# Node passes: whole-table loads of x and skip kept in SBUF, a deeper vector pipeline, and re-peeled loops in the node and edge passes

A Trainium2 kernel in raw Bass, reviewed for correctness before it was run.

## The reference

~~~python
import numpy as np
import jax
import jax.numpy as jnp
def _softmax(x, axis=-1):
    return jax.nn.softmax(x, axis=axis)
def _gelu(x):
    return jax.nn.gelu(x, approximate=True)
def _silu(x):
    return jax.nn.silu(x)
def _sigmoid(x):
    return jax.nn.sigmoid(x)
def _layernorm(x, axis=-1, eps=1e-05):
    m = jnp.mean(x, axis=axis, keepdims=True)
    v = jnp.var(x, axis=axis, keepdims=True)
    return (x - m) / jnp.sqrt(v + eps)
def _scatter_add(tgt, idx, src, axis=0):
    return tgt.at[idx].add(src)
def _segment_sum(src, seg, n):
    return jax.ops.segment_sum(src, seg, n)
kernel_name = 'mk_gnn_ffn_d1_gnn_r32_a14cb3'
def setup_inputs(seed: int=0):
    np.random.seed(seed)
    _w = jnp.asarray
    def _rec_inputs():
        import jax
        import jax.numpy as jnp
        _gk = jax.random.key(seed)
        x = -0.0003713 + 1 * jax.random.normal(jax.random.fold_in(_gk, 1), (3125, 256), jnp.float32)
        src = jax.random.randint(jax.random.fold_in(_gk, 2), (50000,), 0, 3125, jnp.int32)
        dst = jax.random.randint(jax.random.fold_in(_gk, 3), (50000,), 0, 3125, jnp.int32)
        _o = jnp.argsort(dst, stable=True)
        src = src[_o]
        dst = dst[_o]
        edge_attr_194 = 0.000189139 + 1.00015 * jax.random.normal(jax.random.fold_in(_gk, 11), (50000, 194), jnp.float32)
        return (x, src, dst, edge_attr_194)
    x, src, dst, edge_attr_194 = _rec_inputs()
    def _L0_gnn_setup():
        import jax, jax.numpy as jnp
        import numpy as np
        N = 50000
        E = 250000
        IN = 256
        OUT = 256
        H = 4
        C = OUT // H
        MSG = 128
        TIME = 64
        ED = MSG + TIME + 2
        def _glorot(k, shape):
            return (jax.random.normal(k, shape, jnp.float32) / np.sqrt(shape[0])).astype(jnp.float32)
        def _tconv(x, src, dst, edge_attr, Wq, bq, Wk, bk, Wv, bv, We, Ws, bs):
            n = x.shape[0]
            q = (x @ Wq + bq).reshape(n, H, C)
            k = (x @ Wk + bk).reshape(n, H, C)
            v = (x @ Wv + bv).reshape(n, H, C)
            e = (edge_attr @ We).reshape(-1, H, C)
            kj = k[src] + e
            vj = v[src] + e
            logits = jnp.einsum('ehc,ehc->eh', q[dst], kj) / np.sqrt(C)
            m = jax.lax.stop_gradient(jax.ops.segment_max(logits, dst, num_segments=n))
            ex = jnp.exp(logits - m[dst])
            denom = jax.ops.segment_sum(ex, dst, num_segments=n)
            a = ex / (denom[dst] + 1e-16)
            agg = jax.ops.segment_sum(vj * a[:, :, None], dst, num_segments=n)
            return agg.reshape(n, H * C) + x @ Ws + bs
        ks = jax.random.split(jax.random.key(seed), 16)
        z = lambda: jnp.zeros((H * C,), jnp.float32)
        inp = {'x': jax.random.normal(ks[0], (N, IN), jnp.float32), 'edge_index': jax.random.randint(ks[1], (2, E), 0, N), 'edge_attr': jax.random.normal(ks[2], (E, ED), jnp.float32), 'Wq1': _glorot(ks[3], (IN, H * C)), 'bq1': z(), 'Wk1': _glorot(ks[4], (IN, H * C)), 'bk1': z(), 'Wv1': _glorot(ks[5], (IN, H * C)), 'bv1': z(), 'We1': _glorot(ks[6], (ED, H * C)), 'Ws1': _glorot(ks[7], (IN, H * C)), 'bs1': z(), 'Wq2': _glorot(ks[8], (OUT, H * C)), 'bq2': z(), 'Wk2': _glorot(ks[9], (OUT, H * C)), 'bk2': z(), 'Wv2': _glorot(ks[10], (OUT, H * C)), 'bv2': z(), 'We2': _glorot(ks[11], (ED, H * C)), 'Ws2': _glorot(ks[12], (OUT, H * C)), 'bs2': z()}
        return inp
    _L0_gnn_all = _L0_gnn_setup()
    _L0_gnn_in = {k: v for k, v in _L0_gnn_all.items() if k in ('Wq1', 'bq1', 'Wk1', 'bk1', 'Wv1', 'bv1', 'We1', 'Ws1', 'bs1', 'Wq2', 'bq2', 'Wk2', 'bk2', 'Wv2', 'bv2', 'We2', 'Ws2', 'bs2')}
    del _L0_gnn_all
    def _L0_ffn_setup():
        import jax, jax.numpy as jnp
        import numpy as np
        B, S, D, E, H, K = (4, 128, 256, 8, 512, 2)
        key = jax.random.key(seed)
        ks = jax.random.split(key, 6)
        x = jax.random.normal(ks[0], (B, S, D), jnp.float32)
        Wg = jax.random.normal(ks[1], (D, E), jnp.float32) * 0.02
        bg = jnp.zeros((E,), jnp.float32)
        W1 = jax.random.normal(ks[2], (E, D, H), jnp.float32) * 0.02
        b1 = jnp.zeros((E, H), jnp.float32)
        W2 = jax.random.normal(ks[3], (E, H, D), jnp.float32) * 0.02
        b2 = jnp.zeros((E, D), jnp.float32)
        return {'x': x, 'Wg': Wg, 'bg': bg, 'W1': W1, 'b1': b1, 'W2': W2, 'b2': b2}
    _L0_ffn_all = _L0_ffn_setup()
    _L0_ffn_in = {k: v for k, v in _L0_ffn_all.items() if k in ('Wg', 'bg', 'W1', 'b1', 'W2', 'b2')}
    del _L0_ffn_all
    return {'x': x, 'src': src, 'dst': dst, 'edge_attr_194': edge_attr_194, 'L0_gnn_Wq1': _L0_gnn_in['Wq1'], 'L0_gnn_bq1': _L0_gnn_in['bq1'], 'L0_gnn_Wk1': _L0_gnn_in['Wk1'], 'L0_gnn_bk1': _L0_gnn_in['bk1'], 'L0_gnn_Wv1': _L0_gnn_in['Wv1'], 'L0_gnn_bv1': _L0_gnn_in['bv1'], 'L0_gnn_We1': _L0_gnn_in['We1'], 'L0_gnn_Ws1': _L0_gnn_in['Ws1'], 'L0_gnn_bs1': _L0_gnn_in['bs1'], 'L0_gnn_Wq2': _L0_gnn_in['Wq2'], 'L0_gnn_bq2': _L0_gnn_in['bq2'], 'L0_gnn_Wk2': _L0_gnn_in['Wk2'], 'L0_gnn_bk2': _L0_gnn_in['bk2'], 'L0_gnn_Wv2': _L0_gnn_in['Wv2'], 'L0_gnn_bv2': _L0_gnn_in['bv2'], 'L0_gnn_We2': _L0_gnn_in['We2'], 'L0_gnn_Ws2': _L0_gnn_in['Ws2'], 'L0_gnn_bs2': _L0_gnn_in['bs2'], 'L0_ffn_Wg': _L0_ffn_in['Wg'], 'L0_ffn_bg': _L0_ffn_in['bg'], 'L0_ffn_W1': _L0_ffn_in['W1'], 'L0_ffn_b1': _L0_ffn_in['b1'], 'L0_ffn_W2': _L0_ffn_in['W2'], 'L0_ffn_b2': _L0_ffn_in['b2']}
def reference(x, src, dst, edge_attr_194, L0_gnn_Wq1, L0_gnn_bq1, L0_gnn_Wk1, L0_gnn_bk1, L0_gnn_Wv1, L0_gnn_bv1, L0_gnn_We1, L0_gnn_Ws1, L0_gnn_bs1, L0_gnn_Wq2, L0_gnn_bq2, L0_gnn_Wk2, L0_gnn_bk2, L0_gnn_Wv2, L0_gnn_bv2, L0_gnn_We2, L0_gnn_Ws2, L0_gnn_bs2, L0_ffn_Wg, L0_ffn_bg, L0_ffn_W1, L0_ffn_b1, L0_ffn_W2, L0_ffn_b2):
    import jax
    import jax.numpy as jnp
    def _L0_gnn_ref(x, edge_index, edge_attr, Wq1, bq1, Wk1, bk1, Wv1, bv1, We1, Ws1, bs1, Wq2, bq2, Wk2, bk2, Wv2, bv2, We2, Ws2, bs2):
        import jax, jax.numpy as jnp
        import numpy as np
        N = 50000
        E = 250000
        IN = 256
        OUT = 256
        H = 4
        C = OUT // H
        MSG = 128
        TIME = 64
        ED = MSG + TIME + 2
        def _glorot(k, shape):
            return (jax.random.normal(k, shape, jnp.float32) / np.sqrt(shape[0])).astype(jnp.float32)
        def _tconv(x, src, dst, edge_attr, Wq, bq, Wk, bk, Wv, bv, We, Ws, bs):
            n = x.shape[0]
            q = (x @ Wq + bq).reshape(n, H, C)
            k = (x @ Wk + bk).reshape(n, H, C)
            v = (x @ Wv + bv).reshape(n, H, C)
            e = (edge_attr @ We).reshape(-1, H, C)
            kj = k[src] + e
            vj = v[src] + e
            logits = jnp.einsum('ehc,ehc->eh', q[dst], kj) / np.sqrt(C)
            m = jax.lax.stop_gradient(jax.ops.segment_max(logits, dst, num_segments=n))
            ex = jnp.exp(logits - m[dst])
            denom = jax.ops.segment_sum(ex, dst, num_segments=n)
            a = ex / (denom[dst] + 1e-16)
            agg = jax.ops.segment_sum(vj * a[:, :, None], dst, num_segments=n)
            return agg.reshape(n, H * C) + x @ Ws + bs
        src, dst = (edge_index[0], edge_index[1])
        h = jax.nn.relu(_tconv(x, src, dst, edge_attr, Wq1, bq1, Wk1, bk1, Wv1, bv1, We1, Ws1, bs1))
        return _tconv(h, src, dst, edge_attr, Wq2, bq2, Wk2, bk2, Wv2, bv2, We2, Ws2, bs2)
    def _L0_ffn_ref(x, Wg, bg, W1, b1, W2, b2):
        import jax, jax.numpy as jnp
        import numpy as np
        B, S, D, E, H, K = (4, 128, 256, 8, 512, 2)
        Bv, Sv, Dv = x.shape
        gate_scores = x @ Wg + bg
        _, idx = jax.lax.top_k(gate_scores, K)
        mask = jax.nn.one_hot(idx, E, dtype=x.dtype).sum(axis=-2)
        xf = x.reshape(-1, Dv)
        mf = mask.reshape(-1, E)
        h = jax.nn.gelu(jnp.einsum('td,edh->teh', xf, W1) + b1[None], approximate=False)
        y = jnp.einsum('teh,ehd->ted', h, W2) + b2[None]
        out = jnp.einsum('ted,te->td', y, mf)
        return out.reshape(Bv, Sv, Dv)
    edge_index = jnp.stack([src, dst])
    x = x + _L0_gnn_ref(_layernorm(x, axis=-1), edge_index, edge_attr_194, L0_gnn_Wq1, L0_gnn_bq1, L0_gnn_Wk1, L0_gnn_bk1, L0_gnn_Wv1, L0_gnn_bv1, L0_gnn_We1, L0_gnn_Ws1, L0_gnn_bs1, L0_gnn_Wq2, L0_gnn_bq2, L0_gnn_Wk2, L0_gnn_bk2, L0_gnn_Wv2, L0_gnn_bv2, L0_gnn_We2, L0_gnn_Ws2, L0_gnn_bs2)
    x = x + _L0_ffn_ref(_layernorm(x, axis=-1)[None], L0_ffn_Wg, L0_ffn_bg, L0_ffn_W1, L0_ffn_b1, L0_ffn_W2, L0_ffn_b2)[0]
    return x
_drawn_inputs = setup_inputs
def setup_inputs(seed=0):
    import zlib
    import numpy as np
    out = dict(_drawn_inputs(seed))
    spreads = {'L0_gnn_bq1': (0.0, 0.1),
     'L0_gnn_bk1': (0.0, 0.8),
     'L0_gnn_bv1': (0.0, 0.1),
     'L0_gnn_bs1': (0.0, 0.1),
     'L0_gnn_bq2': (0.0, 0.1),
     'L0_gnn_bk2': (0.0, 0.8),
     'L0_gnn_bv2': (0.0, 0.1),
     'L0_gnn_bs2': (0.0, 0.1),
     'L0_ffn_bg': (0.0, 0.1),
     'L0_ffn_b1': (0.0, 0.339),
     'L0_ffn_b2': (0.0, 0.1)}
    factors = {}
    for name, (base, spread) in spreads.items():
        noise = np.random.default_rng([zlib.crc32(name.encode()), seed]).standard_normal(out[name].shape)
        drawn = base * np.exp(spread * noise) if base else spread * noise
        out[name] = jnp.asarray(drawn.astype(out[name].dtype))
    for name, factor in factors.items():
        out[name] = (out[name] * factor).astype(out[name].dtype)
    return out
~~~

## The kernel before

This version passed the check below.

Parts that the change does not touch are left out, as marked.

~~~python
from contextlib import ExitStack
import numpy as np
import concourse.bass as bass
from concourse import mybir
from concourse.alu_op_type import AluOpType as ALU
P = 128
N, D, H, C = 3125, 256, 4, 64
NB = -(-N // P)
NP = NB * P
E_REAL, ED = 50000, 194
G = 14
PAIRS = G // 2
T = 392
HALVES = T // G
EDGES = T * P
ED0, ED1 = P, ED - P
HW = C + 1
ROW = H * HW + H
MAXAT = H * HW
SLOT = 4 + 2 * D
KAT, VAT = 4, 4 + D
NULL = EDGES
CH, CR = 4, T // 4
XN, XD, XH = 8, 256, 512
HC = XH // P
GT = 5
GN = GT * P
LOW = -1e30
INV = 1.0 / 8.0
EPS = 1e-5
ACT = mybir.ActivationFunctionType
AX = mybir.AxisListType
# ... lines 33 to 37 left out
class Chain:
    def __init__(self, eng, sem, passed=None):
        self.eng, self.sem, self.passed, self.base, self.n = eng, sem, passed, 0, 0
    def after(self, ins, alone=False):
        ins.then_inc(self.sem, 1)
        self.n += 1
        if alone:
            wait_alone(self.eng, self.sem, self.base + self.n, self.passed)
        else:
            self.eng.wait_ge(self.sem, self.base + self.n)
def wait_alone(eng, sem, value, passed):
    eng.wait_ge(sem, value)
    eng.sem_inc(passed, 1)
def kernel_program(nc, a):
    with ExitStack() as ctx:
        dram = lambda name, shape: nc.dram_tensor(name, shape, F32, kind="Internal").ap()
        tables = {"kv": dram("kv_table", (NP, 2 * D)), "q": dram("q_table", (NP, D)),
                  "skip": dram("skip_table", (NP, D)), "part": dram("partials", (EDGES + 1 + T, ROW))}
        keep = lambda name, shape, dt=F32: ctx.enter_context(nc.sbuf_tensor(name, shape, dt))
# ... lines 57 to 80 left out
def setup(nc, a, tables, k):
    with ExitStack() as ctx:
        sb = lambda name, shape, dt=F32: ctx.enter_context(nc.sbuf_tensor("su_" + name, shape, dt))
        sem = lambda name: ctx.enter_context(nc.semaphore("su_" + name))
# ... lines 85 to 90 left out
        U = 8
# ... lines 92 to 100 left out
        ps = ctx.enter_context(nc.psum_tensor("su_ps", [P, 512], F32))
        ps2 = ctx.enter_context(nc.psum_tensor("su_ps2", [P, 512], F32))
        ps3 = ctx.enter_context(nc.psum_tensor("su_ps3", [P, 512], F32))
# ... lines 104 to 107 left out
        def _(sp):
            sp.dma_start(dcol[:], a["dst_cols"]).then_inc(s_in, 16)
            for h in range(H):
                sp.dma_start(drow[h * G:(h + 1) * G], a["dst"].rearrange("(u t e) -> t u e", t=G, e=P)
                             ).then_inc(s_in, 16)
            sp.dma_start(dlb[:], a["dst_last"][None, :].to_broadcast([CR, T])).then_inc(s_in, 16)
            sp.dma_start(dlc[:], a["dst_last_cols"]).then_inc(s_in, 16)
            sp.dma_start(dl4[:], a["dst_last"][None, :].to_broadcast([H, T])).then_inc(s_in, 16)
            sp.wait_ge(s_null, 2)
            sp.dma_start(tables["part"][NULL:NULL + 1], null[:]).then_inc(s_nulled, 16)
            sp.wait_ge(s_nulled, 16)
        @block.gpsimd
# ... lines 120 to 137 left out
        def _(v):
            c = Chain(v, s_v)
            nc.vector.memset(null[:, 0:MAXAT], 0.0).then_inc(s_null, 1)
            nc.vector.memset(null[:, MAXAT:ROW], LOW).then_inc(s_null, 1)
            c.after(nc.vector.memset(zero[:], 0.0))
            v.wait_ge(s_in, 16 * 8)
            c.after(nc.vector.tensor_copy(k["dst_col"][:], dcol[:]))
            c.after(nc.vector.tensor_single_scalar(lo_i[:], dcol[:], P - 1, ALU.bitwise_and))
# ... lines 146 to 149 left out
            c.after(nc.vector.tensor_copy(iota_b[:], iota_p[:]))
            nc.vector.tensor_tensor(hot_hi[:], hi[:].unsqueeze(2).to_broadcast([P, T, NB]),
                                    iota_p[:, None, 0:NB].to_broadcast([P, T, NB]), ALU.is_equal
                                    ).then_inc(s_hot, 1)
            for i in range(U):
                nc.vector.tensor_scalar(hot_lo[:, i], iota_b[:], lo[:, i:i + 1], None, ALU.is_equal
                                        ).then_inc(s_hot, 1)
            with v.Fori(1, T // U) as it:
                for i in range(U):
                    v.wait_ge(s_mm, it * U + (i - U + 1))
                    nc.vector.tensor_scalar(hot_lo[:, i], iota_b[:], lo[:, ds(it * U + i, 1)], None, ALU.is_equal
                                            ).then_inc(s_hot, 1)
            c.after(nc.vector.memset(k["new_fwd"][:], 0.0))
            c.after(nc.vector.memset(k["new_bwd"][:], 0.0))
            c.after(nc.vector.tensor_tensor(k["new_fwd"][:, :, 1:P], drow[:, :, 1:P], drow[:, :, 0:P - 1],
                                            ALU.not_equal))
            c.after(nc.vector.tensor_scalar(k["new_fwd"][:], k["new_fwd"][:], LOW, None, ALU.mult))
            c.after(nc.vector.tensor_copy(k["new_bwd"][:, :, 1:P], k["new_fwd"][:, :, P - 1:0:-1]))
            dl_b = dlb[:, None, :].to_broadcast([CR, CH, T])
            dl_c = dlc[:].unsqueeze(2).to_broadcast([CR, CH, T])
            same = hot_hi[0:CR].rearrange("p t n -> p (t n)")[:, 0:CH * T].rearrange("p (c t) -> p c t", c=CH)
# ... lines 171 to 174 left out
            c.after(nc.vector.tensor_tensor(k["chain_new"][:, 1:T], dl4[:, 1:T], dl4[:, 0:T - 1], ALU.not_equal))
            c.after(nc.vector.tensor_scalar(k["chain_new"][:], k["chain_new"][:], LOW, None, ALU.mult))
            nc.vector.tensor_copy(cnt[:], ps[:, 0:NB]).then_inc(s_cnt, 1)
            v.wait_ge(s_cum, 2)
            c.after(nc.vector.tensor_copy(tot[:], ps3[:, 0:NB]))
            c.after(nc.vector.tensor_tensor_scan(off[:], tot[:], zero[:], 0.0, ALU.add, ALU.add))
            c.after(nc.vector.tensor_tensor(off[:], off[:], tot[:], ALU.subtract))
            c.after(nc.vector.tensor_tensor(cum[:], ps2[:, 0:NB], off[:], ALU.add))
            v.wait_ge(s_cnt, 1)
            c.after(nc.vector.tensor_scalar(g1[:], cnt[:], 0.0, None, ALU.is_gt))
            c.after(nc.vector.tensor_scalar(t1[:], cum[:], -1.0, None, ALU.add))
            c.after(nc.vector.tensor_copy(ti[:], t1[:]))
            c.after(nc.vector.tensor_scalar(t1[:], t1[:], -float(NULL), None, ALU.add))
            c.after(nc.vector.tensor_tensor(t1[:], t1[:], g1[:], ALU.mult))
            c.after(nc.vector.tensor_scalar(t1[:], t1[:], float(NULL), None, ALU.add))
            c.after(nc.vector.tensor_copy(k["row_end"][:], t1[:]))
            c.after(nc.vector.tensor_scalar(t2[:], cum[:], -1.0, 0.0, ALU.add, ALU.max))
            c.after(nc.vector.tensor_copy(ti[:], t2[:]))
            c.after(nc.vector.tensor_single_scalar(ti[:], ti[:], 7, ALU.arith_shift_right))
# ... lines 194 to 198 left out
            c.after(nc.vector.tensor_tensor(t2[:], t2[:], tf[:], ALU.mult))
            c.after(nc.vector.tensor_scalar(t2[:], t2[:], float(NULL), None, ALU.add))
            c.after(nc.vector.tensor_copy(k["row_before"][:], t2[:]))
        @block.tensor
        def _(te):
            def count(n, i):
                te.wait_ge(s_hot, n + 2)
                hi_rows = hot_hi[:, n] if isinstance(n, int) else hot_hi[:, ds(n, 1)].rearrange("p t n -> p (t n)")
                nc.tensor.matmul(ps[:, 0:NB], hot_lo[:, i], hi_rows, start=first(n), stop=last(n)).then_inc(s_mm, 1)
            first = lambda n: isinstance(n, int) and n == 0
            last = lambda n: isinstance(n, int) and n == T - 1
            for i in range(U):
                count(i, i)
            with te.Fori(1, T // U - 1) as it:
                for i in range(U):
                    count(it * U + i, i)
            for i in range(U):
                count(T - U + i, i)
            te.wait_ge(s_cnt, 1)
            nc.tensor.matmul(ps2[:, 0:NB], tri[:], cnt[:], start=True, stop=True).then_inc(s_cum, 1)
            nc.tensor.matmul(ps3[:, 0:NB], ones[:], cnt[:], start=True, stop=True).then_inc(s_cum, 1)
def each(eng, step):
    step(0, 0, 1)
    with eng.Fori(0, (NB - 1) // 2) as it:
        step(it * 2 + 1, 1, it + 1)
        step(it * 2 + 2, 0, it + 2)
def later(j):
    return not isinstance(j, int) or j >= 2
def block_of(ap, j):
    if isinstance(j, int):
        return ap[:, j]
    return ap[:, ds(j, 1)].rearrange("p o d -> p (o d)")
def rows_of(table, j):
    return table[ds(j * P, P)] if not isinstance(j, int) else table[j * P:(j + 1) * P]
def node_blocks(nc, a, tables, k, kind):
    gather, proj, norm = kind != "first", kind != "last", kind != "middle"
    layer = 1 if kind == "first" else 2
    with ExitStack() as ctx:
        sb = lambda name, shape, dt=F32: ctx.enter_context(nc.sbuf_tensor(kind + "_" + name, shape, dt))
        sem = lambda name: ctx.enter_context(nc.semaphore(kind + "_" + name))
        ps_turn = ctx.enter_context(nc.psum_tensor(kind + "_turn", [P, 2, 512], F32))
        ps_out = ctx.enter_context(nc.psum_tensor(kind + "_out", [P, 2, 2, 512], F32))
        z, zT = sb("z", [P, 2, D]), sb("zT", [P, 2, 2, P])
        s_w, s_vec, s_z, s_turn, s_zT, s_mm, s_out = (
            sem(n) for n in ("weights", "vec", "z", "turned", "zT", "products", "outs"))
        s_in = [sem(f"in{i}") for i in range(2)]
        s_passed, s_ppassed = sem("passed"), sem("ppassed")
        if gather:
            skip, part = sb("skip", [P, 2, D]), sb("part", [P, 2, 2, ROW])
            idx = sb("idx", [P, 2, 2], U32)
            mx, dm, sc = sb("mx", [P, H]), sb("dm", [P, 2, H]), sb("sc", [P, 2, H])
            scaled, den = sb("scaled", [P, 2, H, HW]), sb("den", [P, H])
            joined = sb("joined", [P, D])
            s_idx, s_dm, s_sc = sem("idx"), sem("dm"), sem("sc")
            s_part = [sem(f"part{i}") for i in range(2)]
        if norm:
            xin = sb("x", [P, 2, D])
            stats, mv, rs, std = sb("stats", [P, 6]), sb("mv", [P, 2]), sb("rs", [P, 1]), sb("std", [P, 1])
            s_var, s_std = sem("var"), sem("std")
        if proj:
            w, bias = sb("w", [P, 2, 4 * D]), sb("bias", [P, 4 * D])
            outs = sb("outs", [P, 2, 4 * D])
            s_st = [sem(f"stored{i}") for i in range(2)]
        else:
            wg, bg, b2 = sb("wg", [P, 2, XN]), sb("bg", [P, XN]), sb("b2", [XN, D])
            sco, top = sb("sco", [P, XN]), sb("top", [P, 8])
            at_i, at_f, iota = sb("at_i", [P, 8], U32), sb("at_f", [P, 8]), sb("iota", [P, XN])
            hit, gT = sb("hit", [P, 2, XN]), sb("gT", [XN, P])
            s_iota, s_gate, s_hit, s_hitT, s_gT, s_mb, s_x1 = (
                sem(n) for n in ("iota", "gvec", "hit", "hitT", "gT", "maskb2", "x1"))
        loads = 16 * (int(norm) + int(gather))
        block = ctx.enter_context(nc.Block())
        @block.sync
        def _(sp):
            if proj:
                sp.dma_start(w[:], a[f"w{layer}"].rearrange("(c p) n -> p c n", p=P)).then_inc(s_w, 16)
                sp.dma_start(bias[:], a[f"bias{layer}"][None, :].to_broadcast([P, 4 * D])).then_inc(s_w, 16)
            else:
                sp.dma_start(wg[:], a["wg"].rearrange("(c p) n -> p c n", p=P)).then_inc(s_w, 16)
                sp.dma_start(bg[:], a["bg"][None, :].to_broadcast([P, XN])).then_inc(s_w, 16)
                sp.dma_start(b2[:], a["b2"]).then_inc(s_w, 16)
            def load(j, s):
                if norm:
                    sp.dma_start(xin[:, s], rows_of(a["x"], j)).then_inc(s_in[s], 16)
                if gather:
                    sp.dma_start(skip[:, s], rows_of(tables["skip"], j)).then_inc(s_in[s], 16)
            def store(j, s):
                sp.wait_ge(s_out, j + 1)
                for t, c0, c1 in (("kv", 0, 2 * D), ("q", 2 * D, 3 * D), ("skip", 3 * D, 4 * D)):
                    sp.dma_start(rows_of(tables[t], j), outs[:, s, c0:c1]).then_inc(s_st[s], 16)
            load(0, 0)
            load(1, 1)
            if proj:
                store(0, 0)
            with sp.Fori(0, (NB - 1) // 2 - 1) as it:
                sp.wait_ge(s_z, it * 2 + 1)
                load(it * 2 + 2, 0)
                if proj:
                    store(it * 2 + 1, 1)
                sp.wait_ge(s_z, it * 2 + 2)
                load(it * 2 + 3, 1)
                if proj:
                    store(it * 2 + 2, 0)
            sp.wait_ge(s_z, NB - 2)
            load(NB - 1, 0)
            if proj:
                store(NB - 2, 1)
                store(NB - 1, 0)
                sp.wait_ge(s_st[0], 48 * (NB // 2 + 1))
                sp.wait_ge(s_st[1], 48 * (NB // 2))
        @block.gpsimd
        def _(pool):
            if kind == "last":
                nc.gpsimd.iota(iota[:], pattern=[[1, XN]], base=0, channel_multiplier=0,
                               allow_small_or_imprecise_dtypes=True).then_inc(s_iota, 1)
            if gather:
                def step(j, s, use):
                    if later(j):
                        pool.wait_ge(s_z, j - 1)
                    col = slice(j, j + 1) if isinstance(j, int) else ds(j, 1)
                    nc.gpsimd.tensor_copy(idx[:, s, 0:1], k["row_end"][:, col]).then_inc(s_idx, 1)
                    nc.gpsimd.tensor_copy(idx[:, s, 1:2], k["row_before"][:, col]).then_inc(s_idx, 1)
                    wait_alone(pool, s_idx, j * 2 + 2, s_ppassed)
                    for r in range(2):
                        nc.gpsimd.indirect_dma_start(
                            part[:, s, r], None, tables["part"],
                            bass.IndirectOffsetOnAxis(idx[:, s, r:r + 1], 0)).then_inc(s_part[s], 16)
                each(pool, step)
        FRONT = {"first": 3, "middle": 6, "last": 11}[kind]
        BACK = 6
        @block.vector
        def _(v):
            c = Chain(v, s_vec, s_passed)
            def front(j, s, use):
                c.base, c.n = j * FRONT, 0
                v.wait_ge(s_in[s], use * loads)
                if later(j):
                    v.wait_ge(s_turn, j - 1)
                src = xin[:, s] if norm else None
                if gather:
                    v.wait_ge(s_part[s], use * 32)
                    c.after(nc.vector.tensor_tensor(mx[:], part[:, s, 0, MAXAT:ROW], part[:, s, 1, MAXAT:ROW],
                                                    ALU.max))
                    nc.vector.tensor_tensor(dm[:], part[:, s, :, MAXAT:ROW],
                                            mx[:, None, :].to_broadcast([P, 2, H]), ALU.subtract
                                            ).then_inc(s_dm, 1)
                    v.wait_ge(s_sc, j + 1)
                    c.after(nc.vector.tensor_tensor(
                        scaled[:], part[:, s, :, 0:MAXAT].rearrange("p r (h c) -> p r h c", h=H),
                        sc[:].unsqueeze(3).to_broadcast([P, 2, H, HW]), ALU.mult))
                    c.after(nc.vector.tensor_tensor(scaled[:, 0], scaled[:, 0], scaled[:, 1], ALU.add))
                    c.after(nc.vector.tensor_scalar(den[:], scaled[:, 0, :, C], 1e-16, None, ALU.add))
                    c.after(nc.vector.reciprocal(den[:], den[:]))
                    c.after(nc.vector.tensor_tensor(
                        joined[:].rearrange("p (h c) -> p h c", h=H), scaled[:, 0, :, 0:C],
                        den[:].unsqueeze(2).to_broadcast([P, H, C]), ALU.mult))
                    if kind == "middle":
                        nc.vector.tensor_tensor(z[:, s], joined[:], skip[:, s], ALU.add).then_inc(s_z, 1)
                    else:
                        c.after(nc.vector.tensor_tensor(joined[:], joined[:], skip[:, s], ALU.add))
                        src = block_of(k["x1"], j)
                        c.after(nc.vector.tensor_tensor(src, joined[:], xin[:, s], ALU.add), alone=True)
                if kind == "first":
                    wait_alone(v, s_in[s], use * loads, s_passed)
                if norm:
                    c.after(nc.vector.bn_stats(stats[:], src), alone=True)
                    c.after(nc.vector.bn_aggr(mv[:], stats[:]))
                    nc.vector.tensor_scalar(rs[:], mv[:, 1:2], EPS, None, ALU.add).then_inc(s_var, 1)
                    v.wait_ge(s_std, j + 1)
                    c.after(nc.vector.reciprocal(rs[:], std[:]))
                    nc.vector.tensor_scalar(z[:, s], src, mv[:, 0:1], rs[:, 0:1], ALU.subtract, ALU.mult
                                            ).then_inc(s_z, 1)
                assert c.n == FRONT, c.n
            def back_proj(j, s, use):
                v.wait_ge(s_mm, j + 1)
                if later(j):
                    v.wait_ge(s_st[s], (use - 1) * 48)
                nc.vector.tensor_tensor(outs[:, s], ps_out[:, s].rearrange("p b n -> p (b n)"), bias[:], ALU.add
                                        ).then_inc(s_out, 1)
            def back_gate(j, s, use):
                v.wait_ge(s_mm, j + 1)
                g.base, g.n = j * BACK, 0
                g.after(nc.vector.tensor_tensor(sco[:], ps_out[:, s, 0, 0:XN], bg[:], ALU.add), alone=True)
                g.after(nc.vector.max(top[:], sco[:]), alone=True)
                g.after(nc.vector.max_index(at_i[:], top[:], sco[:]))
                g.after(nc.vector.tensor_copy(at_f[:], at_i[:]))
                g.after(nc.vector.tensor_scalar(hit[:, 0], iota[:], at_f[:, 0:1], None, ALU.is_equal))
                g.after(nc.vector.tensor_scalar(hit[:, 1], iota[:], at_f[:, 1:2], None, ALU.is_equal))
                nc.vector.tensor_tensor(block_of(k["gate"], j), hit[:, 0], hit[:, 1], ALU.add)
                nc.vector.tensor_tensor(hit[:, 0], hit[:, 0], hit[:, 1], ALU.add).then_inc(s_hit, 1)
                v.wait_ge(s_hitT, j + 1)
                nc.vector.tensor_copy(gT[:], ps_out[0:XN, s, 0, P:2 * P]).then_inc(s_gT, 1)
                v.wait_ge(s_mb, j + 1)
                nc.vector.tensor_tensor(block_of(k["x1"], j), block_of(k["x1"], j), ps_out[:, s, 1, 0:D], ALU.add
                                        ).then_inc(s_x1, 1)
            v.wait_ge(s_w, 32 if proj else 48)
            if not proj:
                g = Chain(v, s_gate, s_passed)
                v.wait_ge(s_iota, 1)
            back = back_proj if proj else back_gate
            front(0, 0, 1)
            with v.Fori(0, (NB - 1) // 2) as it:
                front(it * 2 + 1, 1, it + 1)
                back(it * 2, 0, it + 1)
                front(it * 2 + 2, 0, it + 2)
                back(it * 2 + 1, 1, it + 1)
            back(NB - 1, 0, NB // 2 + 1)
        @block.scalar
        def _(act):
            def step(j, s, use):
                if gather:
                    act.wait_ge(s_dm, j + 1)
                    nc.scalar.activation(sc[:], dm[:], ACT.Exp, scale=INV).then_inc(s_sc, 1)
                if norm:
                    act.wait_ge(s_var, j + 1)
                    nc.scalar.activation(std[:], rs[:], ACT.Sqrt).then_inc(s_std, 1)
                act.wait_ge(s_turn, j + 1)
                turned = ps_turn[:, s, 0:D].rearrange("p (c n) -> p c n", c=2)
                if kind == "last":
                    nc.scalar.copy(k["xfT"][:, :, ds(j * P, P) if not isinstance(j, int) else slice(0, P)], turned)
                if later(j):
                    act.wait_ge(s_mm, j - 1)
                nc.scalar.activation(zT[:, s], turned, ACT.Relu if kind == "middle" else ACT.Copy
                                     ).then_inc(s_zT, 1)
            each(act, step)
        @block.tensor
        def _(te):
            def turn(j, s):
                te.wait_ge(s_z, j + 1)
                if later(j):
                    te.wait_ge(s_zT, j - 1)
                nc.tensor.transpose(ps_turn[:, s, 0:P], z[:, s, 0:P], k["ident"][:])
                nc.tensor.transpose(ps_turn[:, s, P:D], z[:, s, P:D], k["ident"][:]).then_inc(s_turn, 1)
            def products(j, s, look_back=True):
                te.wait_ge(s_zT, j + 1)
                if look_back:
                    te.wait_ge(s_out if proj else s_x1, j - 1)
                if proj:
                    for b in range(2):
                        for c in range(2):
                            mm = nc.tensor.matmul(ps_out[:, s, b], zT[:, s, c], w[:, c, b * 512:(b + 1) * 512],
                                                  start=(c == 0), stop=(c == 1))
                    mm.then_inc(s_mm, 1)
                else:
                    for c in range(2):
                        mm = nc.tensor.matmul(ps_out[:, s, 0, 0:XN], zT[:, s, c], wg[:, c],
                                              start=(c == 0), stop=(c == 1))
                    mm.then_inc(s_mm, 1)
                    te.wait_ge(s_hit, j + 1)
                    nc.tensor.transpose(ps_out[0:XN, s, 0, P:2 * P], hit[:, 0], k["ident"][:]).then_inc(s_hitT, 1)
                    te.wait_ge(s_gT, j + 1)
                    nc.tensor.matmul(ps_out[:, s, 1, 0:D], gT[:], b2[:], start=True, stop=True).then_inc(s_mb, 1)
            te.wait_ge(s_w, 32 if proj else 48)
            turn(0, 0)
            turn(1, 1)
            products(0, 0, look_back=False)
            with te.Fori(0, (NB - 1) // 2 - 1) as it:
                turn(it * 2 + 2, 0)
                products(it * 2 + 1, 1)
                turn(it * 2 + 3, 1)
                products(it * 2 + 2, 0)
            turn(NB - 1, 0)
            products(NB - 2, 1)
            products(NB - 1, 0)
def edge_pass(nc, a, tables, k, layer):
    with ExitStack() as ctx:
        nm = f"e{layer}_"
        sb = lambda name, shape, dt=F32: ctx.enter_context(nc.sbuf_tensor(nm + name, shape, dt))
        sem = lambda name: ctx.enter_context(nc.semaphore(nm + name))
        ps = lambda name, shape: ctx.enter_context(nc.psum_tensor(nm + name, shape, F32))
# ... lines 469 to 479 left out
        seg = sb("seg", [P, 2, 2, P])
        res = sb("res", [P, 2, G, ROW])
        s_w, s_zero, s_e, s_ee, s_prod, s_lg, s_lT, s_scan, s_mT, s_diff, s_w8, s_seg, s_wv, s_sum, s_res, s_max, s_mcol = (
            sem(n) for n in ("weights", "zeroed", "e", "eInSbuf", "prod", "logits", "turned", "scan", "maxT",
                             "diff", "expw", "seg", "weighted", "sums", "res", "maxBack", "maxcol"))
        s_ld = [sem(f"loaded{i}") for i in range(2)]
        s_tpassed, s_ppassed = sem("tpassed"), sem("ppassed")
        s_dr = [sem(f"drow{i}") for i in range(2)]
        s_g = [sem(f"gathered{i}") for i in range(2)]
        s_st = [sem(f"stored{i}") for i in range(2)]
        block = ctx.enter_context(nc.Block())
        LD = 64
        def stages(eng, stage):
            stage(0, 0, 0, True, False)
            stage(1, 1, 0, True, True)
            with eng.Fori(1, HALVES // 2 - 1) as i:
                stage(i * 2, 0, i, True, True)
                stage(i * 2 + 1, 1, i, True, True)
            last = HALVES // 2 - 1
            stage(HALVES - 2, 0, last, True, True)
            stage(HALVES - 1, 1, last, True, True)
            stage(HALVES, 0, last + 1, False, True)
        def stored(par, half2):
            return half2 - 1 if par == 0 else half2
        def pair_slot(par, p):
            return (PAIRS * par + p) % 2
        def pair_use(par, half2, p):
            return half2 * PAIRS + ((PAIRS * par + p) // 2 + 1)
        @block.sync
        def _(sp):
            w_dram = a[f"we{layer}"]
            sp.wait_ge(s_zero, 2)
            sp.dma_start(we[:, 0], w_dram[0:ED0]).then_inc(s_w, 16)
            sp.dma_start(we[0:ED1, 1], w_dram[ED0:ED]).then_inc(s_w, 16)
            def cols(ap, u, n):
                return ap[:, u * n:(u + 1) * n] if isinstance(u, int) else ap[:, ds(u * n, n)]
            def load(u, par):
                sp.dma_start(ft[:, par, 0], cols(a["ft"][0:ED0], u, G * P)).then_inc(s_ld[par], 16)
                sp.dma_start(ft[0:ED1, par, 1], cols(a["ft"][ED0:ED], u, G * P)).then_inc(s_ld[par], 16)
                sp.dma_start(si[:, par], cols(a["src_cols"], u, G)).then_inc(s_ld[par], 16)
                sp.dma_start(qi[:, par], cols(a["dst_cols"], u, G)).then_inc(s_ld[par], 16)
            def stage(u, par, half2, has_a, has_c):
                if isinstance(u, int) and u == 0:
                    load(0, 0)
                if has_c:
                    sp.wait_ge(s_lg, u * PAIRS)
                if has_a and not (isinstance(u, int) and u == HALVES - 1):
                    load(u + 1, 1 - par)
                if has_a:
                    if not (isinstance(u, int) and u < 2):
                        sp.wait_ge(s_seg, (u - 1) * PAIRS)
                    row = a["dst"][u * G * P:(u + 1) * G * P] if isinstance(u, int) else a["dst"][ds(u * G * P, G * P)]
                    sp.dma_start(drow[:, par], row[None, :].to_broadcast([P, G * P])).then_inc(s_dr[par], 16)
                if has_c:
                    sp.wait_ge(s_res, u * PAIRS)
                    sp.wait_ge(s_mcol, u)
                    lo = (u - 1) * (G * P)
                    rows = tables["part"][lo:lo + G * P] if isinstance(u, int) else tables["part"][ds(lo, G * P)]
                    sp.dma_start(rows.rearrange("(t p) w -> p t w", p=P), res[:, 1 - par]).then_inc(s_st[1 - par], 16)
            stages(sp, stage)
            for i in range(2):
                sp.wait_ge(s_st[i], 16 * (HALVES // 2))
        @block.gpsimd
        def _(pool):
            nc.gpsimd.memset(we[:], 0.0).then_inc(s_zero, 1)
            nc.gpsimd.memset(ft[:, :, 1], 0.0).then_inc(s_zero, 1)
            def stage(u, par, half2, has_a, has_c):
                if not has_a:
                    return
                wait_alone(pool, s_ld[par], half2 * LD + LD, s_ppassed)
                for p in range(PAIRS):
                    slot = pair_slot(par, p)
                    pair = u * PAIRS + p
                    if not isinstance(u, int) or pair >= 2:
                        wait_alone(pool, s_prod, pair - 1, s_ppassed)
                    for i in range(2):
                        nc.gpsimd.indirect_dma_start(
                            qg[:, slot, i], None, tables["q"],
                            bass.IndirectOffsetOnAxis(qi[:, par, 2 * p + i:2 * p + i + 1].bitcast(U32), 0)
                        ).then_inc(s_g[slot], 16)
                    wait_alone(pool, s_ee, pair + 1, s_ppassed)
                    for i in range(2):
                        nc.gpsimd.indirect_dma_start(
                            work[:, par, 2 * p + i, KAT:SLOT], None, tables["kv"],
                            bass.IndirectOffsetOnAxis(si[:, par, 2 * p + i:2 * p + i + 1].bitcast(U32), 0),
                            compute_op=ALU.add).then_inc(s_g[slot], 16)
            stages(pool, stage)
        @block.tensor
        def _(te):
            te.wait_ge(s_w, 32)
            def features(u, par, half2, p):
                pair = u * PAIRS + p
                if not isinstance(u, int) or pair >= 2:
                    te.wait_ge(s_ee, pair - 1)
                for i in range(2):
# ... lines 575 to 579 left out
            def sums(u, par, p):
# ... lines 581 to 589 left out
                mm.then_inc(s_sum, 1)
            def stage(u, par, half2, has_a, has_c):
                if has_a:
                    te.wait_ge(s_ld[par], half2 * LD + LD)
# ... lines 594 to 609 left out
        def _(act):
            def copy_e(u, par, p):
# ... lines 612 to 615 left out
                nc.scalar.copy(
                    work[:, par, 2 * p:2 * p + 2, KAT:SLOT].rearrange("p t (o d) -> p t o d", o=2),
                    ps_e[:, pair_slot(par, p), :, None, :].to_broadcast([P, 2, 2, D])).then_inc(s_ee, 1)
            def stage(u, par, half2, has_a, has_c):
                if has_a:
                    copy_e(u, par, 0)
# ... lines 622 to 638 left out
        def _(v):
# ... lines 640 to 670 left out
            def weigh(u, par, p):
# ... lines 672 to 681 left out
                nc.vector.tensor_tensor(
                    rows[:, :, :, 0:C], work[:, 1 - par, 2 * p:2 * p + 2, VAT:SLOT].rearrange(
                        "p t (h c) -> p t h c", h=H),
                    rows[:, :, :, C:HW].to_broadcast([P, 2, H, C]), ALU.mult).then_inc(s_wv, 1)
            def stage(u, par, half2, has_a, has_c):
                if has_c:
                    maxima(u, par, half2)
# ... lines 689 to 702 left out
def chain_pass(nc, a, tables, k, layer):
    with ExitStack() as ctx:
        nm = f"c{layer}_"
        sb = lambda name, shape, dt=F32: ctx.enter_context(nc.sbuf_tensor(nm + name, shape, dt))
        sem = lambda name: ctx.enter_context(nc.semaphore(nm + name))
        ps = lambda name, shape: ctx.enter_context(nc.psum_tensor(nm + name, shape, F32))
# ... lines 709 to 718 left out
        def _(sp):
            rows = tables["part"][0:EDGES].rearrange("(c r p) w -> p r c w", c=CH, p=P)
            sp.dma_start(last[:], rows[P - 1]).then_inc(s_in, 16)
            sp.wait_ge(s_out, CH)
            sp.wait_ge(s_m, 1)
# ... lines 724 to 727 left out
        def _(te):
            te.wait_ge(s_in, 16)
            for c in range(CH):
                tr = nc.tensor.transpose(ps_t[0:H, c * CR:(c + 1) * CR], last[:, c, MAXAT:ROW],
# ... lines 732 to 775 left out
        def _(act):
# ... lines 777 to 779 left out
            for c in range(CH):
                act.wait_ge(s_o, c + 1)
                nc.scalar.copy(out[:, c, 0:MAXAT], ps_o[0:CR, c % 2, 0:MAXAT]).then_inc(s_out, 1)
def experts(nc, a, k):
    with ExitStack() as ctx:
        sb = lambda name, shape, dt=F32: ctx.enter_context(nc.sbuf_tensor("x_" + name, shape, dt))
        sem = lambda name: ctx.enter_context(nc.semaphore("x_" + name))
        ps = lambda name, shape: ctx.enter_context(nc.psum_tensor("x_" + name, shape, F32))
# ... lines 788 to 795 left out
        block = ctx.enter_context(nc.Block())
        def turns(eng, turn):
            for n in range(2):
                turn(n, n, 0, 0, n)
# ... lines 800 to 807 left out
        def _(sp):
            sp.dma_start(b1[:], a["b1_cols"]).then_inc(s_b1, 16)
            def turn(n, s, use, g, e):
                if not isinstance(n, int):
                    sp.wait_ge(s_y, n * GT - GT)
# ... lines 813 to 819 left out
            sp.dma_start(a["out"][0:full * P].rearrange("(b p) d -> p b d", p=P), k["x1"][:, 0:full]
                         ).then_inc(s_out, 16)
            sp.dma_start(a["out"][full * P:N], k["x1"][0:N - full * P, full]).then_inc(s_out, 16)
            sp.wait_ge(s_out, 32)
        @block.tensor
        def _(te):
            def turn(n, s, use, g, e):
                te.wait_ge(s_wt[s], use * 32 + 32)
                for hc in range(HC):
                    if not isinstance(n, int) or n * HC + hc >= 2:
# ... lines 830 to 847 left out
        def _(act):
            act.wait_ge(s_b1, 16)
            def turn(n, s, use, g, e):
                for hc in range(HC):
                    act.wait_ge(s_h, n * HC + hc + 1)
# ... lines 853 to 859 left out
        def _(v):
            def turn(n, s, use, g, e):
                for b in range(GT):
                    v.wait_ge(s_y, n * GT + b + 1)
# ... lines 864 to 869 left out
                    nc.vector.scalar_tensor_tensor(out=x1, in0=ps_y[:, (s * GT + b) % 2, 0:XD], scalar=m, in1=x1,
                                                   op0=ALU.mult, op1=ALU.add).then_inc(s_acc, 1)
            turns(v, turn)
def kernel(x, src, dst, edge_attr_194, **w):
# ... lines 874 to 896 left out
    aps = {n[3:]: nc.dram_tensor(n, v.shape, mybir.dt.from_np(v.dtype), kind="ExternalInput").ap()
           for n, v in arrays.items()}
    aps["out"] = nc.dram_tensor("out", (N, D), F32, kind="ExternalOutput").ap()
# ... lines 900 to 903 left out
~~~

## The change

The node passes stop loading x and skip one block at a time. Two bulk DMAs per table, blocks 0 to 2 and blocks 3 to 24, fill a full `[P, NB, D]` buffer, and the last pass loads x straight into `k["x1"]` and adds to it in place. With the loads out of the way, the sync engine only stores, and the vector engine runs `front` two blocks ahead of `back` so that it waits less on the other engines. The first blocks are peeled as static steps in `each`, in the tensor loop and in the edge pass's `stages`.

~~~diff
--- before.py
+++ after.py
@@ -218,17 +218,21 @@
             nc.tensor.matmul(ps2[:, 0:NB], tri[:], cnt[:], start=True, stop=True).then_inc(s_cum, 1)
             nc.tensor.matmul(ps3[:, 0:NB], ones[:], cnt[:], start=True, stop=True).then_inc(s_cum, 1)
 def each(eng, step):
     step(0, 0, 1)
-    with eng.Fori(0, (NB - 1) // 2) as it:
+    step(1, 1, 1)
+    step(2, 0, 2)
+    with eng.Fori(1, (NB - 1) // 2) as it:
         step(it * 2 + 1, 1, it + 1)
         step(it * 2 + 2, 0, it + 2)
 def later(j):
     return not isinstance(j, int) or j >= 2
 def block_of(ap, j):
     if isinstance(j, int):
         return ap[:, j]
     return ap[:, ds(j, 1)].rearrange("p o d -> p (o d)")
+def blocks(table):
+    return table.rearrange("(b p) d -> p b d", p=P)
 def rows_of(table, j):
     return table[ds(j * P, P)] if not isinstance(j, int) else table[j * P:(j + 1) * P]
 def node_blocks(nc, a, tables, k, kind):
     gather, proj, norm = kind != "first", kind != "last", kind != "middle"
@@ -243,17 +247,17 @@
             sem(n) for n in ("weights", "vec", "z", "turned", "zT", "products", "outs"))
         s_in = [sem(f"in{i}") for i in range(2)]
         s_passed, s_ppassed = sem("passed"), sem("ppassed")
         if gather:
-            skip, part = sb("skip", [P, 2, D]), sb("part", [P, 2, 2, ROW])
+            skip, part = sb("skip", [P, NB, D]), sb("part", [P, 2, 2, ROW])
             idx = sb("idx", [P, 2, 2], U32)
             mx, dm, sc = sb("mx", [P, H]), sb("dm", [P, 2, H]), sb("sc", [P, 2, H])
             scaled, den = sb("scaled", [P, 2, H, HW]), sb("den", [P, H])
             joined = sb("joined", [P, D])
             s_idx, s_dm, s_sc = sem("idx"), sem("dm"), sem("sc")
             s_part = [sem(f"part{i}") for i in range(2)]
         if norm:
-            xin = sb("x", [P, 2, D])
+            xin = k["x1"] if kind == "last" else sb("x", [P, NB, D])
             stats, mv, rs, std = sb("stats", [P, 6]), sb("mv", [P, 2]), sb("rs", [P, 1]), sb("std", [P, 1])
             s_var, s_std = sem("var"), sem("std")
         if proj:
             w, bias = sb("w", [P, 2, 4 * D]), sb("bias", [P, 4 * D])
@@ -276,35 +280,19 @@
             else:
                 sp.dma_start(wg[:], a["wg"].rearrange("(c p) n -> p c n", p=P)).then_inc(s_w, 16)
                 sp.dma_start(bg[:], a["bg"][None, :].to_broadcast([P, XN])).then_inc(s_w, 16)
                 sp.dma_start(b2[:], a["b2"]).then_inc(s_w, 16)
-            def load(j, s):
+            for part_of, lo, hi in ((0, 0, 3), (1, 3, NB)):
                 if norm:
-                    sp.dma_start(xin[:, s], rows_of(a["x"], j)).then_inc(s_in[s], 16)
+                    sp.dma_start(xin[:, lo:hi], blocks(a["x"])[:, lo:hi]).then_inc(s_in[part_of], 16)
                 if gather:
-                    sp.dma_start(skip[:, s], rows_of(tables["skip"], j)).then_inc(s_in[s], 16)
+                    sp.dma_start(skip[:, lo:hi], blocks(tables["skip"])[:, lo:hi]).then_inc(s_in[part_of], 16)
             def store(j, s):
                 sp.wait_ge(s_out, j + 1)
                 for t, c0, c1 in (("kv", 0, 2 * D), ("q", 2 * D, 3 * D), ("skip", 3 * D, 4 * D)):
                     sp.dma_start(rows_of(tables[t], j), outs[:, s, c0:c1]).then_inc(s_st[s], 16)
-            load(0, 0)
-            load(1, 1)
             if proj:
-                store(0, 0)
-            with sp.Fori(0, (NB - 1) // 2 - 1) as it:
-                sp.wait_ge(s_z, it * 2 + 1)
-                load(it * 2 + 2, 0)
-                if proj:
-                    store(it * 2 + 1, 1)
-                sp.wait_ge(s_z, it * 2 + 2)
-                load(it * 2 + 3, 1)
-                if proj:
-                    store(it * 2 + 2, 0)
-            sp.wait_ge(s_z, NB - 2)
-            load(NB - 1, 0)
-            if proj:
-                store(NB - 2, 1)
-                store(NB - 1, 0)
+                each(sp, lambda j, s, use: store(j, s))
                 sp.wait_ge(s_st[0], 48 * (NB // 2 + 1))
                 sp.wait_ge(s_st[1], 48 * (NB // 2))
         @block.gpsimd
         def _(pool):
@@ -330,12 +318,13 @@
         def _(v):
             c = Chain(v, s_vec, s_passed)
             def front(j, s, use):
                 c.base, c.n = j * FRONT, 0
-                v.wait_ge(s_in[s], use * loads)
+                if isinstance(j, int) and j == 0:
+                    v.wait_ge(s_in[0], loads)
                 if later(j):
                     v.wait_ge(s_turn, j - 1)
-                src = xin[:, s] if norm else None
+                src = block_of(xin, j) if norm else None
                 if gather:
                     v.wait_ge(s_part[s], use * 32)
                     c.after(nc.vector.tensor_tensor(mx[:], part[:, s, 0, MAXAT:ROW], part[:, s, 1, MAXAT:ROW],
                                                     ALU.max))
@@ -352,15 +341,12 @@
                     c.after(nc.vector.tensor_tensor(
                         joined[:].rearrange("p (h c) -> p h c", h=H), scaled[:, 0, :, 0:C],
                         den[:].unsqueeze(2).to_broadcast([P, H, C]), ALU.mult))
                     if kind == "middle":
-                        nc.vector.tensor_tensor(z[:, s], joined[:], skip[:, s], ALU.add).then_inc(s_z, 1)
+                        nc.vector.tensor_tensor(z[:, s], joined[:], block_of(skip, j), ALU.add).then_inc(s_z, 1)
                     else:
-                        c.after(nc.vector.tensor_tensor(joined[:], joined[:], skip[:, s], ALU.add))
-                        src = block_of(k["x1"], j)
-                        c.after(nc.vector.tensor_tensor(src, joined[:], xin[:, s], ALU.add), alone=True)
-                if kind == "first":
-                    wait_alone(v, s_in[s], use * loads, s_passed)
+                        c.after(nc.vector.tensor_tensor(joined[:], joined[:], block_of(skip, j), ALU.add))
+                        c.after(nc.vector.tensor_tensor(src, joined[:], src, ALU.add), alone=True)
                 if norm:
                     c.after(nc.vector.bn_stats(stats[:], src), alone=True)
                     c.after(nc.vector.bn_aggr(mv[:], stats[:]))
                     nc.vector.tensor_scalar(rs[:], mv[:, 1:2], EPS, None, ALU.add).then_inc(s_var, 1)
@@ -396,13 +382,22 @@
                 g = Chain(v, s_gate, s_passed)
                 v.wait_ge(s_iota, 1)
             back = back_proj if proj else back_gate
             front(0, 0, 1)
-            with v.Fori(0, (NB - 1) // 2) as it:
+            front(1, 1, 1)
+            front(2, 0, 2)
+            back(0, 0, 1)
+            v.wait_ge(s_in[1], loads)
+            front(3, 1, 2)
+            back(1, 1, 1)
+            with v.Fori(2, (NB - 1) // 2) as it:
+                front(it * 2, 0, it + 1)
+                back(it * 2 - 2, 0, it)
                 front(it * 2 + 1, 1, it + 1)
-                back(it * 2, 0, it + 1)
-                front(it * 2 + 2, 0, it + 2)
-                back(it * 2 + 1, 1, it + 1)
+                back(it * 2 - 1, 1, it)
+            front(NB - 1, 0, NB // 2 + 1)
+            back(NB - 3, 0, NB // 2)
+            back(NB - 2, 1, NB // 2)
             back(NB - 1, 0, NB // 2 + 1)
         @block.scalar
         def _(act):
             def step(j, s, use):
@@ -414,9 +409,9 @@
                     nc.scalar.activation(std[:], rs[:], ACT.Sqrt).then_inc(s_std, 1)
                 act.wait_ge(s_turn, j + 1)
                 turned = ps_turn[:, s, 0:D].rearrange("p (c n) -> p c n", c=2)
                 if kind == "last":
-                    nc.scalar.copy(k["xfT"][:, :, ds(j * P, P) if not isinstance(j, int) else slice(0, P)], turned)
+                    nc.scalar.copy(k["xfT"][:, :, ds(j * P, P) if not isinstance(j, int) else slice(j * P, j * P + P)], turned)
                 if later(j):
                     act.wait_ge(s_mm, j - 1)
                 nc.scalar.activation(zT[:, s], turned, ACT.Relu if kind == "middle" else ACT.Copy
                                      ).then_inc(s_zT, 1)
@@ -428,11 +423,11 @@
                 if later(j):
                     te.wait_ge(s_zT, j - 1)
                 nc.tensor.transpose(ps_turn[:, s, 0:P], z[:, s, 0:P], k["ident"][:])
                 nc.tensor.transpose(ps_turn[:, s, P:D], z[:, s, P:D], k["ident"][:]).then_inc(s_turn, 1)
-            def products(j, s, look_back=True):
+            def products(j, s):
                 te.wait_ge(s_zT, j + 1)
-                if look_back:
+                if later(j):
                     te.wait_ge(s_out if proj else s_x1, j - 1)
                 if proj:
                     for b in range(2):
                         for c in range(2):
@@ -450,10 +445,14 @@
                     nc.tensor.matmul(ps_out[:, s, 1, 0:D], gT[:], b2[:], start=True, stop=True).then_inc(s_mb, 1)
             te.wait_ge(s_w, 32 if proj else 48)
             turn(0, 0)
             turn(1, 1)
-            products(0, 0, look_back=False)
-            with te.Fori(0, (NB - 1) // 2 - 1) as it:
+            products(0, 0)
+            turn(2, 0)
+            products(1, 1)
+            turn(3, 1)
+            products(2, 0)
+            with te.Fori(1, (NB - 1) // 2 - 1) as it:
                 turn(it * 2 + 2, 0)
                 products(it * 2 + 1, 1)
                 turn(it * 2 + 3, 1)
                 products(it * 2 + 2, 0)
@@ -491,15 +490,14 @@
         LD = 64
         def stages(eng, stage):
             stage(0, 0, 0, True, False)
             stage(1, 1, 0, True, True)
+            stage(2, 0, 1, True, True)
             with eng.Fori(1, HALVES // 2 - 1) as i:
-                stage(i * 2, 0, i, True, True)
                 stage(i * 2 + 1, 1, i, True, True)
-            last = HALVES // 2 - 1
-            stage(HALVES - 2, 0, last, True, True)
-            stage(HALVES - 1, 1, last, True, True)
-            stage(HALVES, 0, last + 1, False, True)
+                stage(i * 2 + 2, 0, i + 1, True, True)
+            stage(HALVES - 1, 1, HALVES // 2 - 1, True, True)
+            stage(HALVES, 0, HALVES // 2, False, True)
         def stored(par, half2):
             return half2 - 1 if par == 0 else half2
         def pair_slot(par, p):
             return (PAIRS * par + p) % 2
~~~

## The check

The check is the build for the chip, then a run in the instruction-level simulator with its race detector on. The run must end, and the outputs must be finite and agree with the reference within bounds. The ways it can end:

A. it passes
B. a data race: two accesses to the same memory (SBUF, PSUM or DRAM) that nothing orders, a PSUM bank conflict among them
C. a semaphore race: a wait that different increments can meet, or an increment or clear that is not ordered with a wait and can change what the wait sees
D. deadlock or hang: instructions wait on each other for ever, whether the build finds the cycle, the simulator stops, or the run times out
E. NaN or inf turns up in an output or on the way
F. wrong values: finite, but they differ from the reference by more than the check allows
G. a read of memory that was never written or still holds another tile's data, or an access out of bounds
H. the build refuses the kernel: no space, an operand or instruction that the hardware rules do not allow, or a check of the builder such as low-precision accumulation
I. the chip stops the program with an error

## The review, before the run

NB is 25, `(NB - 1) // 2` is 12 and HALVES is 28.

**Trip coverage.**
- `each` runs 0, 1, 2, then 3..24.
- Vector fronts run 0..3, then 4..23, then 24. Backs run 0, 1, then 2..21, then 22, 23, 24. Every `use` matches `j // 2 + 1`.
- Tensor turns run 0..3, 4..23, 24. Products run 0..2, 3..22, 23, 24.
- `stages` covers 0..28 with `half2 = u // 2`. Stage 2 becomes static and stage 26 becomes dynamic. The visible guards (`u < 2`, `pair >= 2`, `u == HALVES - 1`) still hold; some edge-pass code is not shown.

**Loads.** `s_in[0]` and `s_in[1]` each receive exactly `loads` (16 or 32), and each wait asks for that full total. `front(0)` waits for part 0, and `v.wait_ge(s_in[1], loads)` stands before `front(3)`. Safe.

**skip_table in the middle pass.** It is both read and overwritten. Stores 0..2 write rows 0..383, while part 1 reads rows 384..3199. Store j ≥ 3 needs `s_out >= 4`, which follows the `s_in[1]` wait. Safe.

**x1 in place.** The DMA of blocks 3..24 overlaps only vector work on blocks 0..2. The in-place add has identical input and output patterns. Safe.

**Ring buffers.**
- `z`: front(j) waits `s_turn >= j - 1`.
- `ps_turn`: turn(j) waits `s_zT >= j - 1`.
- `zT`: the scalar engine waits `s_mm >= j - 1`.
- `ps_out`: products(j) waits `s_out` or `s_x1 >= j - 1`.
- `outs`: back waits `(use - 1) * 48`.
- `part` and `idx`: the pool waits `s_z >= j - 1`.

All hold at the new depth. Final store counts are 48·13 and 48·12.

**Deadlock.** front(j+2) needs scalar step j+1, so it needs turn(j+1), which follows products(j-1). In the last pass that needs back(j-1), which the vector engine has already run. The tail 24, 22, 23, 24 closes the same way.

**Chains.** FRONT stays 3, 6 and 11. The bases remain in program order. `mv`, `rs` and `stats` are reused across adjacent fronts exactly as front(0) to front(1) already did.

**Space and indices.** The full buffers cost 25,600 bytes per partition each. With weights, bias and outs, a node pass adds roughly 50 to 56 KB, which looks safe. The static `xfT` slice is corrected to `j * P`.

**Least trusted: the vector waits in front of `bn_stats` in the first pass.** The old code ended that wait group with `wait_alone(v, s_in[s], use * loads, s_passed)`, although `s_in` had already been waited on earlier in `front`. It added no data ordering. Its effect was to put a `sem_inc` between the waits and `bn_stats`. Nothing visible waits on `s_passed`.

The same separation precedes every visible `bn_stats`, `bn_aggr`, `max`, `max_index` and indirect DMA. Ordinary tensor ops follow plain `wait_ge`. That pattern suggests a wait is folded into the following instruction, and that these instructions cannot carry one, at least not with a value computed in a loop.

The change deletes that line. In the "first" kind there is no gather, so `v.wait_ge(s_turn, j - 1)` is now followed directly by `c.after(nc.vector.bn_stats(stats[:], src), alone=True)`. In the `Fori(2, 12)` body that happens twice per trip with a runtime value. It also happens with constants at j = 2, 3 and 24, and with the `s_in[0]` wait at j = 0, and j = 3 has two waits in a row. The `alone=True` there separates only the wait after `bn_stats`, not the one before it. The last pass is protected by `alone=True` on the preceding x1 add, and the middle pass has no `bn_stats`.

The ordering remains logically right, so a race or wrong value is unlikely. If the inferred restriction is real, the build rejects the instruction. The doubt is that no line shown states the restriction.

Numerics are unchanged.

Chances: A 28%, B 4%, C 2%, D 3%, E 1%, F 2%, G 2%, H 56%, I 2%.

Forecast: H.

## The result

The version passed the check.

## An earlier try

An earlier version of this change read memory that it had not written, or went out of bounds:

~~~text
RuntimeError: Attempt to read data for sbuf tensor xfT (id: 100) accessed memory that's potentially conflicting with
  - e2_ft (line 465, 
~~~

From that version to this one:

~~~diff
--- before.py
+++ after.py
@@ -404,19 +404,19 @@
                 if gather:
                     act.wait_ge(s_dm, j + 1)
                     nc.scalar.activation(sc[:], dm[:], ACT.Exp, scale=INV).then_inc(s_sc, 1)
                 if norm:
                     act.wait_ge(s_var, j + 1)
                     nc.scalar.activation(std[:], rs[:], ACT.Sqrt).then_inc(s_std, 1)
                 act.wait_ge(s_turn, j + 1)
                 turned = ps_turn[:, s, 0:D].rearrange("p (c n) -> p c n", c=2)
                 if kind == "last":
-                    nc.scalar.copy(k["xfT"][:, :, ds(j * P, P) if not isinstance(j, int) else slice(0, P)], turned)
+                    nc.scalar.copy(k["xfT"][:, :, ds(j * P, P) if not isinstance(j, int) else slice(j * P, j * P + P)], turned)
                 if later(j):
                     act.wait_ge(s_mm, j - 1)
                 nc.scalar.activation(zT[:, s], turned, ACT.Relu if kind == "middle" else ACT.Copy
                                      ).then_inc(s_zT, 1)
             each(act, step)
         @block.tensor
         def _(te):
             def turn(j, s):
                 te.wait_ge(s_z, j + 1)
~~~

## Which parts matter

Each of these was run through the same check:

- the change without its part at lines 280 to 306 (from `def load(j, s):`) of the kernel before: failed with a data race ("RaceCondition: Single-core race (core 0) / READ(first_x) without proper synchronization with prior op WRITE(first_x) that updates first_in1 to 16, but this READ only waited on first_in1 >= 0. The prior op is SDMA packets on HWDGE queue of SP (qSPDynamicHW) engines 0,1,2,3,4,5,6,7,8,9,10,11,12,13,14,15 (#12 on engine 0). / Prior Instruction I-416 :  SP DMACopy out=[dt.float32@first_x_set+256:[[6400, 128], [1, 256]]] in=[dt.float32@in_x_set+32768:[[256, 128], [1, 256]]] queue=qSPDynamicHW mode=Copy oob_is_err=True cce_op=AluOpType.bypass single_packet=Fals")
- the change without its part at lines 334 to 362 (from `v.wait_ge(s_in[s], use * loads)`) of the kernel before: deadlocked ("DeadlockException: Deadlock detected! / simulate(): machine quiescent with 6 timeline(s) still parked — deadlock: /   core 0 I-418: parked on SemWait { wait: SyncWait { sync_type: semaphore, id: 115, ant_name: Some("first_outs"), wait_mode: sem_ge_imm, wait_value: Some(1), wait_reg: None }, receive_overhead_ns: 0 }")
- the change without its part at lines 400 to 418 (from `with v.Fori(0, (NB - 1) // 2) as it:`) of the kernel before: failed with a data race ("RaceCondition: Single-core race (core 0) / READ(first_x) without proper synchronization with prior op WRITE(first_x) that updates first_in1 to 16, but this READ only waited on first_in1 >= 0. The prior op is SDMA packets on HWDGE queue of SP (qSPDynamicHW) engines 0,1,2,3,4,5,6,7,8,9,10,11,12,13,14,15 (#12 on engine 0). / Prior Instruction I-416 :  SP DMACopy out=[dt.float32@first_x_set+768:[[6400, 128], [256, 22], [1, 256]]] in=[dt.float32@in_x_set+98304:[[256, 128], [32768, 22], [1, 256]]] queue=qSPDynamicHW mode=Copy oob_is_err=True cce_op=AluOpType.b")

## Why

The version holds because the three parts that moved the loads fit together, and because each place that newly receives a constant block number uses it correctly.

**Bulk loads against the vector engine.** In the first pass each part of `for part_of, lo, hi in ((0, 0, 3), (1, 3, NB)):` raises its own semaphore once by 16, and `loads` is 16. Fronts 0, 1 and 2 read blocks 0 to 2, which `v.wait_ge(s_in[0], loads)` covers. Front 3 is the first reader of part 1, and `v.wait_ge(s_in[1], loads)` stands before it in the vector stream. In the last pass each part has two DMAs, x and skip, and `loads` is 32, so the wait again asks for the full total. Three runs, each with one part put back, show how tightly this fits:

- With the old vector loop there is no wait on `s_in[1]`. The detector named the write at `first_x_set+768`, which is 3 · 256, the start of block 3, and "only waited on first_in1 >= 0". (Lines 400 to 418 include the old `xfT` slice too, but this failure is in the first pass.)
- With the old loads, block 1 arrives on `s_in[1]`, while the new vector code takes it as covered by `s_in[0]`. The detector named `first_x_set+256`, which is block 1.
- With the old wait `v.wait_ge(s_in[s], use * loads)`, front 2 asks `s_in[0]` for 32, and only 16 ever come. Front 2 stands before `back(0, 0, 1)`, so `s_out` stays 0. The message shows a wait for `first_outs` at 1, which is `sp.wait_ge(s_out, j + 1)` of store 0. The vector engine's own park is counted from the code, since the printed text stops before it.

**`xfT`.** The old `each` gave only block 0 as a Python integer, so `slice(0, P)` was right. The new one also gives 1 and 2. The earlier try kept `slice(0, P)`, so blocks 1 and 2 landed on block 0's columns and columns 128 to 383 were never written. The simulator then refused a read of `xfT` that conflicted with `e2_ft`. `slice(j * P, j * P + P)` is the whole difference from that try.

**Fronts two ahead of backs.** By reading, every two-slot buffer keeps a look-back of two: `v.wait_ge(s_turn, j - 1)` for `z`, `te.wait_ge(s_zT, j - 1)` for `ps_turn`, `act.wait_ge(s_mm, j - 1)` for `zT`, the wait on `s_out` or `s_x1` for `ps_out`, `v.wait_ge(s_st[s], (use - 1) * 48)` for `outs`, and `pool.wait_ge(s_z, j - 1)` for `part` and `idx`. In the last pass front(j+2) needs scalar step j+1, then turn(j+1), then products(j-1), then back(j-1). The vector stream has already issued that back. One front earlier than this would close a cycle. That variant was not run.

**Skip table in the middle pass.** Part 1 reads rows from 384 on, and store 3 is the first to write there. It waits for back 3, which stands behind the `s_in[1]` wait.

**The dropped `wait_alone`.** It repeated a wait already made and raised `s_passed`, on which no printed line waits. The build accepted `bn_stats` with ordinary waits in front of it. No run isolates this deletion, so the reason that line existed stays open. The edge pass's re-peeling was not run alone either; its stages still cover 0 to 28 once each.

## On a chip

The pass gives no timing, so whether the bulk loads and the deeper pipeline save time is not run. The Trainium skill's page "ScalarE: Activation LUTs" says Exp and Sqrt are table approximations, generated to budgets of 400 and 65536 ULP. Nothing shown says whether the dropped `wait_alone` before `bn_stats` matters on a chip.

## The review in hindsight

The forecast H was wrong; A had 28%. The step that failed is "That pattern suggests a wait is folded into the following instruction, and that these instructions cannot carry one". It turned a coding habit, `wait_alone` before certain instructions, into a build rule without any line that states one. The review itself wrote that "no line shown states the restriction" and still gave it 56%.

What the code does show is that `wait_alone` is only `eng.wait_ge(sem, value)` and `eng.sem_inc(passed, 1)`. The deleted call repeated a satisfied wait, and no printed line waits on `s_passed`. The code does not prove that the build would accept the deletion, but a habit alone was thin ground for 56%.

The rest of the review held. Its load counts and the `s_in[1]` wait before `front(3)` are what the left-out runs confirm, and it saw the corrected `xfT` slice, the earlier try's fault, though only in half a line.

## What to carry to other kernels

When loop trips are peeled into static steps, look at every branch on `isinstance(j, int)`: a constant that was right when only trip 0 was static goes wrong for trips 1 and 2, as `slice(0, P)` did. When per-block loads become bulk loads, recount producer and consumer together: which semaphore covers each block, what total it ever reaches, and which wait stands before the first read of each part. Here the new loads with the old waits deadlocked, and the old loads with the new waits raced. A redundant-looking wait idiom does not by itself establish a build rule; before removing one, check what else orders the same accesses, and leave its reason open if no run isolates the removal.
